# A change to a kernel

A Trainium2 kernel in Tile for eight cores. Each change is traced through the code before it is run; then its result is given, and at the end why.

## The inputs

From the reference program:

~~~python
kernel_name = 'mk_prb_d1_jaxref_r8_286d53'
~~~

The reference program's inputs, by name, type and shape, before any split over the cores:

~~~text
L0_attn_hidden_states: bfloat16 [2, 1024, 256]
L0_attn_Wq: bfloat16 [256, 2048]
L0_attn_Wk: bfloat16 [256, 512]
L0_attn_Wv: bfloat16 [256, 512]
L0_attn_Wo: bfloat16 [2048, 256]
L0_ffn_Wg: bfloat16 [256, 8]
L0_ffn_w1: bfloat16 [8, 256, 1024]
L0_ffn_w2: bfloat16 [8, 1024, 256]
~~~

## The kernel

This version passes the check below.

~~~python
import numpy as np
from concourse import mybir
import concourse.bass as bass
F32 = mybir.dt.float32
BF = mybir.dt.bfloat16
F16 = mybir.dt.float16
I32 = mybir.dt.int32
U32 = mybir.dt.uint32
AF = mybir.ActivationFunctionType
ALU = mybir.AluOpType
AX = mybir.AxisListType
GROUP = [list(range(8))]
EPS = 1e-5
def input_shard_spec():
    e8 = ("core_a", "core_b", "hbm")
    kv = ("core_b", "hbm")
    return {
        "L0_attn_Wq": (None, kv),
        "L0_attn_Wk": (None, kv),
        "L0_attn_Wv": (None, kv),
        "L0_attn_Wo": (kv, None),
        "L0_ffn_w1": (e8, None, None),
        "L0_ffn_w2": (e8, None, None),
    }
def _tables():
    d, n = 128, 1024
    inv = (1.0 / np.float32(10000.0) ** (np.arange(0, d, 2, dtype=np.float32) / np.float32(d))).astype(np.float32)
    f = np.arange(n, dtype=np.float32)[:, None] * inv[None, :]
    c, s = np.cos(f).T, np.sin(f).T
    cos = np.concatenate([c, c], 0).astype(np.float16)
    sin = np.concatenate([-s, s], 0).astype(np.float16)
    return cos, sin
def kernel(tc, ins, outs):
    nc = tc.nc
    x = ins["L0_attn_hidden_states"]
    xf = x.rearrange("b t d -> (b t) d")
    wq_d, wk_d, wv_d, wo_d = (ins["L0_attn_W" + s] for s in "qkvo")
    wg_d, w1_d, w2_d = ins["L0_ffn_Wg"], ins["L0_ffn_w1"], ins["L0_ffn_w2"]
    out = outs[0]
    cos_np, sin_np = _tables()
    cos_d = nc.inline_tensor(cos_np, name="rope_cos")
    sin_d = nc.inline_tensor(sin_np, name="rope_sin")
    pid_s = nc.sync.partition_id()
    pid_v = nc.vector.partition_id()
    nc.scalar.preload_act_table_set("natural_log_exp_and_others")
    with tc.sbuf_pool(name="sb", bufs=1) as sb, tc.sbuf_pool(name="wk", bufs=2) as wkp, \
         tc.psum_pool(name="ps", bufs=2) as ps, tc.tile_pool(name="dr", bufs=1, space=bass.MemoryType.DRAM) as dr:
        FTAG, MB = ("m", 2), 2
        def psS():
            return ps.tile([128, 512], F32, name="S", tag="S", bufs=2)
        def psM(cols=512, dt=F32):
            return ps.tile([128, cols], dt, name="m", tag="m", bufs=MB)
        def psF():
            return ps.tile([128, 512], F32, name=FTAG[0], tag=FTAG[0], bufs=FTAG[1])
        def psG(cols=512, dt=F32):
            return ps.tile([128, cols], dt, name="g", tag="g", bufs=2)
        def psS16(cols, dt):
            return ps.tile([128, cols], dt, name="S", tag="S", bufs=2)
        def psY(cols=258, dt=F32):
            return ps.tile([128, cols], dt, name="y", tag="y", bufs=2)
        xb = sb.tile([128, 8, 256], BF, name="xb")
        xo = sb.tile([128, 2, 256], BF, name="xo")
        xbd = lambda g: xf[bass.ds((pid_s // 4) * 1024 + g * 512, 512), :].rearrange("(n p) d -> p n d", p=128)
        nc.sync.dma_start(out=xb[:, 0:4, :], in_=xbd(0))
        nc.sync.dma_start(out=xo[:], in_=xf[bass.ds(pid_s * 256, 256), :].rearrange("(n p) d -> p n d", p=128))
        nc.sync.dma_start(out=xb[:, 4:8, :], in_=xbd(1))
        wk = sb.tile([128, 2, 128], BF, name="wk")
        nc.scalar.dma_start(out=wk[:], in_=wk_d.rearrange("(k p) e -> p k e", p=128))
        wg = sb.tile([128, 2, 8], BF, name="wg")
        nc.scalar.dma_start(out=wg[:], in_=wg_d.rearrange("(k p) e -> p k e", p=128))
        wq = sb.tile([128, 2, 512], BF, name="wq")
        nc.sync.dma_start(out=wq[:], in_=wq_d.rearrange("(k p) e -> p k e", p=128))
        cos = sb.tile([128, 1024], F16, name="cos")
        sin = sb.tile([128, 1024], F16, name="sin")
        nc.sync.dma_start(out=cos[:], in_=cos_d[:])
        nc.sync.dma_start(out=sin[:], in_=sin_d[:])
        wv = sb.tile([128, 2, 128], BF, name="wv")
        nc.sync.dma_start(out=wv[:], in_=wv_d.rearrange("(k p) e -> p k e", p=128))
        w1 = sb.tile([128, 2, 1024], BF, name="w1")
        w2 = sb.tile([128, 8, 256], BF, name="w2")
        wo = sb.tile([128, 4, 256], BF, name="wo")
        xfin = sb.tile([128, 2, 256], BF, name="xfin")
        xt = x.rearrange("b (c s a) d -> s c a b d", c=8, s=8)
        def late_loads():
            for i in range(2):
                nc.sync.dma_start(out=moe_d[i * 1024:(i + 1) * 1024, :].rearrange("(p n) d -> p (n d)", p=128), in_=zero[:])
            nc.sync.dma_start(out=wo[:], in_=wo_d.rearrange("(k p) f -> p k f", p=128))
            nc.sync.dma_start(out=w1[:], in_=w1_d[0].rearrange("(k p) f -> p k f", p=128))
            nc.sync.dma_start(out=w2[:], in_=w2_d[0].rearrange("(k p) f -> p k f", p=128))
            for c in range(8):
                nc.sync.dma_start(out=xfin[c * 16:(c + 1) * 16], in_=xt[bass.ds(pid_s, 1), c].rearrange("s a b d -> (s a) b d"))
        epst = sb.tile([128, 1], F32, name="epst")
        nc.gpsimd.memset(epst[:], EPS)
        ident = sb.tile([128, 128], BF, name="ident")
        identh = sb.tile([128, 128], F16, name="identh")
        identf = sb.tile([128, 128], F32, name="identf")
        caus = sb.tile([128, 128], BF, name="caus")
        tri = sb.tile([128, 128], BF, name="tri")
        ones = sb.tile([128, 128], BF, name="ones")
        twos = sb.tile([128, 1], BF, name="twos")
        iota_r = sb.tile([128, 128], BF, name="iota_r")
        nc.gpsimd.memset(ones[:], 1.0)
        nc.gpsimd.memset(twos[:], 2.0)
        for t, op in ((ident, ALU.is_equal), (identh, ALU.is_equal), (identf, ALU.is_equal), (caus, ALU.is_ge), (tri, ALU.is_gt)):
            nc.gpsimd.affine_select(t[:], ones[:], pattern=[[1, 128]], compare_op=op, fill=0.0, base=0, channel_multiplier=-1)
        nc.gpsimd.iota(iota_r[:], pattern=[[1, 128]], base=0, channel_multiplier=0, allow_small_or_imprecise_dtypes=True)
        cst = sb.tile([128, 16, 6], BF, name="cst")
        lo_i = sb.tile([128, 3, 16], I32, name="lo_i")
        nc.gpsimd.memset(cst[:], 0.0)
        nc.gpsimd.iota(cst[:, :, 0], pattern=[[128, 16]], base=-4096, channel_multiplier=0, allow_small_or_imprecise_dtypes=True)
        nc.gpsimd.iota(cst[:, :, 1], pattern=[[1, 2], [32, 8]], base=0, channel_multiplier=0, allow_small_or_imprecise_dtypes=True)
        nc.gpsimd.iota(cst[:, :, 2], pattern=[[0, 16]], base=0, channel_multiplier=1, allow_small_or_imprecise_dtypes=True)
        nc.gpsimd.iota(lo_i[:, 0], pattern=[[0, 16]], base=0, channel_multiplier=1)
        nc.vector.tensor_single_scalar(lo_i[:, 1], lo_i[:, 0], 4, ALU.arith_shift_right)
        nc.vector.tensor_single_scalar(lo_i[:, 2], lo_i[:, 0], 15, ALU.bitwise_and)
        nc.vector.tensor_scalar(cst[:, :, 3], lo_i[:, 1], 256.0, -4096.0, ALU.mult, ALU.add)
        nc.vector.tensor_scalar(cst[:, :, 5], lo_i[:, 2], 2.0, None, ALU.mult)
        tieb = sb.tile([128, 8], F32, name="tieb")
        nc.gpsimd.iota(tieb[:], pattern=[[1, 8]], base=0, channel_multiplier=0, allow_small_or_imprecise_dtypes=True)
        iota5 = sb.tile([128, 5], BF, name="iota5")
        nc.gpsimd.iota(iota5[:], pattern=[[1, 5]], base=0, channel_multiplier=0, allow_small_or_imprecise_dtypes=True)
        zero = sb.tile([128, 2048], BF, name="zero")
        nc.gpsimd.memset(zero[:].bitcast(F32), 0.0)
        moe_d = dr.tile([2048, 256], BF, name="moe_d")
        xg = sb.tile([128, 5, 256], BF, name="xg")
        nc.gpsimd.memset(xg[:].bitcast(F32), 0.0)
        z16 = sb.tile([128, 16], F32, name="z16")
        nc.gpsimd.memset(z16[:], 0.0)
        vx = sb.tile([128, 8, 129], BF, name="vx")
        nc.gpsimd.memset(vx[:, :, 128:129], 2.0)
        def after(later, earlier, why):
            tc.add_manual_dep(later.ins, earlier.ins.name, mybir.DependencyInfo(mybir.DependencyClass.NoSync, mybir.DependencyReason.DATA), reason=why)
        def exchange(dst, src, stream, **pat):
            with tc.collective(replica_groups=GROUP, shared_outs=[dst], sems=1, stream=stream) as cc:
                n = cc.remote_dma_broadcast_einops(dst, src, remote_sem=cc.sems[0], **pat)
                return cc.wait_inc(cc.sems[0], n, acquire=[dst])
        def layer_stats(src, n, tag):
            st = sb.tile([128, n, 6], F32, name="st" + tag)
            mv = sb.tile([128, n, 2], F32, name="mv" + tag)
            for i in range(n):
                nc.vector.bn_stats(st[:, i, :], src[:, i, :])
            for i in range(n):
                nc.vector.bn_aggr(mv[:, i, :], st[:, i, :])
            rs = sb.tile([128, n], F32, name="rs" + tag)
            nc.scalar.activation(rs[:], mv[:, :, 1], AF.Ln, bias=epst[:])
            nc.scalar.activation(rs[:], rs[:], AF.Exp, scale=-0.5)
            return mv, rs
        def normalise(dst, src, mv, rs, n, tag, on_act):
            nb = sb.tile([128, n], F32, name="nb" + tag)
            nc.vector.scalar_tensor_tensor(nb[:], mv[:, :, 0], -1.0, rs[:], ALU.mult, ALU.mult)
            for i in range(n):
                if i in on_act:
                    nc.scalar.activation(dst[:, i, :], src[:, i, :], AF.Identity, scale=rs[:, i:i + 1], bias=nb[:, i:i + 1])
                else:
                    nc.vector.tensor_scalar(dst[:, i, :], src[:, i, :], mv[:, i, 0:1], rs[:, i:i + 1], ALU.subtract, ALU.mult)
        def transpose_to(dst, src, t0, ntiles, evac, idt, dt, pst):
            for k in range(2):
                p = pst(1024, dt)
                for i in range(ntiles):
                    nc.tensor.transpose(p[:, i * 128:(i + 1) * 128], src[:, t0 + i, k * 128:(k + 1) * 128], idt[:])
                evac(dst[:, k, t0 * 128:(t0 + ntiles) * 128], p[:, 0:ntiles * 128])
        warm = psY(512)
        for i in range(11):
            nc.tensor.matmul(warm[:], lhsT=ident[:], rhs=ones[:].unsqueeze(1).broadcast_to([128, 4, 128]), start=True, stop=True)
        xn = sb.tile([128, 8, 256], F16, name="xn")
        xnT = sb.tile([128, 2, 1024], F16, name="xnT")
        ek = sb.tile([128, 1024], BF, name="ek")
        l1 = sb.tile([128, 1024], F32, name="l1", tag="l1")
        kb = sb.tile([128, 1024], F16, name="kb")
        ksw = sb.tile([128, 1024], F16, name="ksw")
        kw = sb.tile([128, 1024], F16, name="kw")
        krot = sb.tile([128, 1024], F16, name="krot")
        G = sb.tile([128, 8, 128], F32, name="G", tag="G")
        Gf = G[:].rearrange("p c t -> p (c t)")
        qrot = sb.tile([128, 8, 4, 128], F16, name="qrot")
        eq = sb.tile([128, 8, 4, 128], BF, name="eq")
        qt = sb.tile([128, 8, 4, 128], BF, name="qt")
        rls = sb.tile([128, 8, 4], F32, name="rls")
        rz = sb.tile([128, 40], F32, name="rz")
        rzq = rz[:, 0:32].rearrange("p (c h) -> p c h", c=8)
        rzk = rz[:, 32:40]
        vg = sb.tile([128, 8, 128], BF, name="vg")
        Gm = sb.tile([128, 8], F32, name="Gm")
        D = sb.tile([128, 8, 128], F32, name="D")
        Ep = sb.tile([128, 8, 128], BF, name="Ep")
        En = sb.tile([128, 8, 128], BF, name="En")
        Fd = sb.tile([128, 7], F32, name="Fd")
        Fc = sb.tile([128, 7], F32, name="Fc")
        kt = sb.tile([128, 1024], BF, name="kt")
        ktT = sb.tile([128, 8, 128], BF, name="ktT")
        v3 = lambda a: a.rearrange("p (c t) -> p c t", c=4)
        def proj(p, w, g):
            for k in range(2):
                nc.tensor.matmul(p[:], lhsT=w(k), rhs=xnT[:, k, g * 512:(g + 1) * 512], start=k == 0, stop=k == 1)
        def ln_group(g):
            mvb, rsb = layer_stats(xb[:, g * 4:g * 4 + 4], 4, "b%d" % g)
            normalise(xn[:, g * 4:g * 4 + 4], xb[:, g * 4:g * 4 + 4], mvb, rsb, 4, "b%d" % g, () if g else (1,))
            transpose_to(xnT, xn, g * 4, 4, nc.scalar.copy, identh, F16, psS16)
        def k_group(g):
            ts = slice(g * 512, (g + 1) * 512)
            kp = psY(512)
            proj(kp, lambda k: wk[:, k, :], g)
            nc.vector.tensor_copy(kb[:, ts], kp[:])
            nc.scalar.activation(ek[:, ts], kp[:], AF.Exp)
            nc.sync.dma_start(out=ksw[0:64, ts], in_=kb[64:128, ts])
            nc.sync.dma_start(out=ksw[64:128, ts], in_=kb[0:64, ts])
            nc.scalar.activation(l1[:, ts], ek[:, ts], AF.Ln, bias=1.0)
            nc.vector.tensor_tensor_scan(Gf[:, ts], kp[:], l1[:, ts], 0.0 if g == 0 else Gf[:, 511:512], ALU.add, ALU.subtract)
        def k_rope(g):
            ts = slice(g * 512, (g + 1) * 512)
            (nc.gpsimd if g else nc.vector).tensor_mul(kw[:, ts], kb[:, ts], cos[:, ts])
            nc.vector.tensor_mul(ksw[:, ts], ksw[:, ts], sin[:, ts])
            nc.vector.tensor_add(krot[:, ts], kw[:, ts], ksw[:, ts])
        qbt = {}
        def q_group(g):
            c4 = slice(g * 4, g * 4 + 4)
            ts = slice(g * 512, (g + 1) * 512)
            qbt[g] = qb = sb.tile([128, 4, 512], F16, name="qb%d" % g)
            for hp in range(2):
                qc = wkp.tile([128, 2, 512], F16, name="qc")
                qsw = wkp.tile([128, 2, 512], F16, name="qsw")
                hs = slice(hp * 2, hp * 2 + 2)
                for j in range(2):
                    h = hp * 2 + j
                    qp = psS() if hp else psM()
                    proj(qp, lambda k: wq[:, k, h * 128:(h + 1) * 128], g)
                    nc.scalar.copy(qb[:, h, :], qp[:])
                nc.sync.dma_start(out=qsw[0:64], in_=qb[64:128, hs])
                nc.sync.dma_start(out=qsw[64:128], in_=qb[0:64, hs])
                cs2 = cos[:, ts].unsqueeze(1).broadcast_to([128, 2, 512])
                sn2 = sin[:, ts].unsqueeze(1).broadcast_to([128, 2, 512])
                nc.gpsimd.tensor_mul(qc[:], qb[:, hs], cs2)
                nc.vector.tensor_mul(qsw[:], qsw[:], sn2)
                qo = qrot[:, c4, hs, :].rearrange("p c h t -> p h c t")
                h4 = lambda a: a[:].rearrange("p h (c t) -> p h c t", c=4)
                nc.vector.tensor_add(qo, h4(qc), h4(qsw))
        def v_group(g):
            c4 = slice(g * 4, g * 4 + 4)
            vp = psG()
            for c in range(4):
                for k in range(2):
                    nc.tensor.matmul(vp[:, c * 128:(c + 1) * 128], lhsT=xnT[:, k, (g * 4 + c) * 128:(g * 4 + c + 1) * 128], rhs=wv[:, k, :], start=k == 0, stop=k == 1)
            nc.scalar.copy(vx[:, c4, 0:128], v3(vp[:]))
        def features(g):
            c4 = slice(g * 4, g * 4 + 4)
            ts = slice(g * 512, (g + 1) * 512)
            mp = psG(512)
            for c in range(4):
                nc.tensor.matmul(mp[:, 256 + c:257 + c], lhsT=ek[:, (g * 4 + c) * 128:(g * 4 + c + 1) * 128], rhs=ones[:, 0:1], start=True, stop=True)
            nc.vector.reciprocal(rzk[:, c4], mp[:, 256:260])
            nc.gpsimd.tensor_mul(vg[:, c4], vx[:, c4, 0:128], rzk[:, c4].unsqueeze(2).broadcast_to([128, 4, 128]))
            nc.vector.tensor_copy(Gm[:, c4], G[:, c4, 63])
            nc.gpsimd.tensor_sub(D[:, c4], G[:, c4], Gm[:, c4].unsqueeze(2).broadcast_to([128, 4, 128]))
            nc.scalar.activation(En[:, c4], D[:, c4], AF.Exp, scale=-1.0 / 16)
            nc.vector.tensor_mul(kt[:, ts], ek[:, ts], En[:, c4].rearrange("p c t -> p (c t)"))
            p = mp[:, 0:256].bitcast(BF)
            for c in range(4):
                nc.tensor.transpose(p[:, c * 128:(c + 1) * 128], kt[:, (g * 4 + c) * 128:(g * 4 + c + 1) * 128], ident[:])
            nc.scalar.copy(ktT[:, c4].rearrange("p c d -> p (c d)"), p)
            nc.scalar.activation(Ep[:, c4], D[:, c4], AF.Exp, scale=1.0 / 16)
            for h in range(4):
                nc.scalar.activation(eq[:, c4, h, :], v3(qbt[g][:, h, :]), AF.Exp)
            f = slice(0, 3) if g == 0 else slice(3, 7)
            f1 = slice(f.start + 1, f.stop + 1)
            nc.vector.tensor_sub(Fd[:, f], Gm[:, f1], Gm[:, f])
            nc.scalar.activation(Fc[:, f], Fd[:, f], AF.Exp, scale=1.0 / 16)
            for c in range(4):
                nc.gpsimd.tensor_mul(qt[:, g * 4 + c], eq[:, g * 4 + c], Ep[:, g * 4 + c].unsqueeze(1).broadcast_to([128, 4, 128]))
                for h in range(4):
                    nc.tensor.matmul(mp[:, 260 + c * 4 + h:261 + c * 4 + h], lhsT=eq[:, g * 4 + c, h, :], rhs=twos[:], start=True, stop=True)
            nc.vector.reciprocal(rzq[:, c4].rearrange("p c h -> p (c h)"), mp[:, 260:276])
        lgs = {}
        oh_t = [None]
        def logits():
            mvo, rso = layer_stats(xo, 2, "o")
            xoT = sb.tile([128, 2, 256], BF, name="xoT")
            p = psG(512, BF)
            for k in range(2):
                for n in range(2):
                    nc.tensor.transpose(p[:, k * 256 + n * 128:k * 256 + n * 128 + 128], xo[:, n, k * 128:(k + 1) * 128], ident[:])
            nc.vector.tensor_copy(xoT[:].rearrange("p k t -> p (k t)"), p[:])
            lg = psG(256)
            for n in range(2):
                for k in range(2):
                    nc.tensor.matmul(lg[:, n * 8:n * 8 + 8], lhsT=xoT[:, k, n * 128:(n + 1) * 128], rhs=wg[:, k, 0:8], start=k == 0, stop=k == 1)
            for k in range(2):
                nc.tensor.matmul(lg[:, 16:24], lhsT=ones[:], rhs=wg[:, k, 0:8], start=k == 0, stop=k == 1)
            lgm = sb.tile([128, 2, 8], F32, name="lgm")
            cs = sb.tile([128, 8], F32, name="cs")
            nc.vector.tensor_copy(cs[:], lg[:, 16:24])
            tmp8 = sb.tile([128, 2, 8], F32, name="tmp8")
            for n in range(2):
                nc.vector.scalar_tensor_tensor(tmp8[:, n, :], cs[:], mvo[:, n, 0:1], lg[:, n * 8:n * 8 + 8], ALU.mult, ALU.subtract)
                nc.vector.tensor_scalar(tmp8[:, n, :], tmp8[:, n, :], rso[:, n:n + 1], -1.0, ALU.mult, ALU.mult)
                nc.vector.scalar_tensor_tensor(lgm[:, n, :], tieb[:], -2.0 ** -22, tmp8[:, n, :], ALU.mult, ALU.add)
            lgT = sb.tile([16, 128], F32, name="lgT")
            pt = lg[:, 128:256]
            nc.tensor.transpose(pt[0:16, :], lgm[:].rearrange("p n e -> p (n e)"), identf[:])
            nc.vector.tensor_copy(lgT[:], pt[0:16, :])
            lgs[0] = LGT = sb.tile([16, 8, 128], F32, name="LGT")
            exchange(LGT[:], lgT[:], "lg", repeat="R p t -> S p R t")
        idx = sb.tile([128, 10], U32, name="idx")
        def route():
            LGT = lgs[0]
            rp = psM(256)
            for r in range(8):
                nc.tensor.transpose(rp[:, r * 16:r * 16 + 16], LGT[:, r, :], identf[0:16, 0:16])
            LG = sb.tile([128, 16, 8], F32, name="LG")
            nc.vector.tensor_copy(LG[:].rearrange("p t e -> p (t e)"), rp[:, 0:128])
            m1 = sb.tile([128, 16], F32, name="m1")
            nc.vector.reduce_max(m1[:], LG[:], axis=AX.X)
            eqm = sb.tile([128, 16, 8], F32, name="eqm")
            nc.vector.tensor_tensor(eqm[:], LG[:], m1[:].unsqueeze(2).broadcast_to([128, 16, 8]), ALU.is_equal)
            L2 = sb.tile([128, 16, 8], F32, name="L2")
            nc.vector.scalar_tensor_tensor(L2[:], eqm[:], -1e30, LG[:], ALU.mult, ALU.add)
            m2 = sb.tile([128, 16], F32, name="m2")
            nc.vector.reduce_max(m2[:], L2[:], axis=AX.X)
            sel = sb.tile([128, 16], BF, name="sel")
            nc.vector.tensor_tensor(sel[:], LG[:, :, bass.ds(pid_v, 1)].rearrange("p t e -> p (t e)"), m2[:], ALU.is_ge)
            nc.tensor.matmul(rp[:, 128:144], lhsT=tri[:], rhs=sel[:], start=True, stop=True)
            nc.tensor.matmul(rp[:, 144:160], lhsT=ones[:], rhs=sel[:], start=True, stop=True)
            tot = sb.tile([128, 16], F32, name="tot")
            nc.vector.tensor_copy(tot[:], rp[:, 144:160])
            inc = sb.tile([128, 16], F32, name="inc")
            nc.vector.tensor_tensor_scan(inc[:], tot[:], z16[:], 4096.0, ALU.add, ALU.add)
            pos = sb.tile([128, 16], F32, name="pos")
            nc.vector.tensor_sub(pos[:], inc[:], tot[:])
            nc.vector.tensor_add(pos[:], pos[:], rp[:, 128:144])
            posi = sb.tile([128, 16], I32, name="posi")
            nc.vector.scalar_tensor_tensor(posi[:], sel[:], -4096.0, pos[:], ALU.mult, ALU.add)
            rgi = sb.tile([128, 2, 16], I32, name="rgi")
            nc.vector.tensor_single_scalar(rgi[:, 0], posi[:], 127, ALU.bitwise_and)
            nc.vector.tensor_single_scalar(rgi[:, 1], posi[:], 7, ALU.arith_shift_right)
            rg = sb.tile([128, 2, 16], F32, name="rg")
            nc.vector.tensor_copy(rg[:], rgi[:])
            gm = sb.tile([128, 16, 5], BF, name="gm")
            nc.vector.tensor_tensor(gm[:], iota5[:].unsqueeze(1).broadcast_to([128, 16, 5]),
                                    rg[:, 1].unsqueeze(2).broadcast_to([128, 16, 5]), ALU.is_equal)
            oh_t[0] = oh = sb.tile([128, 16, 128], BF, name="oh")
            for n in range(16):
                nc.vector.tensor_scalar(oh[:, n, :], iota_r[:], rg[:, 0, n:n + 1], None, ALU.is_equal)
            Rr = sb.tile([128, 16, 6, 5], BF, name="Rr")
            nc.vector.tensor_tensor(Rr[:], gm[:].unsqueeze(2).broadcast_to([128, 16, 6, 5]),
                                    cst[:].unsqueeze(3).broadcast_to([128, 16, 6, 5]), ALU.mult)
            ip = rp[:, 160:170]
            for n in range(16):
                for k in range(3):
                    nc.tensor.matmul(ip, lhsT=oh[:, n, :], rhs=Rr[:, n, 2 * k:2 * k + 2, :].rearrange("p a b -> p (a b)"), start=n == 0 and k == 0, stop=n == 15 and k == 2)
            nc.vector.tensor_scalar_add(idx[:], ip, 4096.0)
            for s in range(5):
                nc.gpsimd.indirect_dma_start(out=xg[:, s, :], out_offset=None, in_=xf, in_offset=bass.IndirectOffsetOnAxis(ap=idx[:, s:s + 1], axis=0), oob_is_err=False)
        part = sb.tile([128, 8, 256], BF, name="part")
        Sp = sb.tile([128, 8, 128], BF, name="Sp")
        gnt, ynt = {}, {}
        Tc = [None]
        def states(g):
            U = psG()
            n = 4 if g == 0 else 3
            for c in range(n):
                nc.tensor.matmul(U[:, c * 128:(c + 1) * 128], lhsT=ktT[:, g * 4 + c, :], rhs=vg[:, g * 4 + c, :], start=True, stop=True)
            for c in range(g * 4, g * 4 + n):
                u = U[:, (c % 4) * 128:(c % 4 + 1) * 128]
                T = wkp.tile([128, 128], F32, name="T")
                if c == 0:
                    nc.vector.tensor_copy(T[:], u)
                else:
                    nc.vector.scalar_tensor_tensor(T[:], Tc[0][:], Fc[:, c - 1:c], u, ALU.mult, ALU.add)
                if c == 4:
                    nc.scalar.activation(Sp[:, c], Tc[0][:], AF.Copy, scale=Fc[:, c - 1:c])
                if c != 3:
                    nc.scalar.activation(Sp[:, c + 1], T[:], AF.Copy, scale=Fc[:, c:c + 1])
                Tc[0] = T
        def gla(c):
            qc = qt[:, c].rearrange("p h t -> p (h t)")
            a = psG()
            nc.tensor.matmul(a[:], lhsT=kt[:, c * 128:(c + 1) * 128], rhs=qc, start=True, stop=True)
            Am = wkp.tile([128, 4, 128], BF, name="Am")
            nc.vector.scalar_tensor_tensor(Am[:], a[:].rearrange("p (h t) -> p h t", h=4), rzk[:, c:c + 1], caus[:].unsqueeze(1).broadcast_to([128, 4, 128]), ALU.mult, ALU.mult)
            go = psG()
            for h in range(4):
                nc.tensor.matmul(go[:, h * 128:(h + 1) * 128], lhsT=Am[:, h, :], rhs=vx[:, c, 0:128], start=True, stop=c == 0)
                if c > 0:
                    nc.tensor.matmul(go[:, h * 128:(h + 1) * 128], lhsT=qt[:, c, h, :], rhs=Sp[:, c], start=False, stop=True)
            gnt[c] = gn = wkp.tile([128, 4, 128], BF, name="gn", bufs=4)
            nc.vector.tensor_mul(gn[:], go[:].rearrange("p (h d) -> p h d", h=4), rzq[:, c].unsqueeze(2).broadcast_to([128, 4, 128]))
        def soft(c):
            PT = wkp.tile([128, 8, 512], BF, name="PT")
            qr = qrot[:, c].rearrange("p h t -> p (h t)")
            for i in [c] + list(range(c)):
                s = psS()
                nc.tensor.matmul(s[:], lhsT=krot[:, i * 128:(i + 1) * 128], rhs=qr, start=True, stop=True)
                nc.scalar.activation(PT[:, i, :], s[:], AF.Exp, scale=128 ** -0.5)
                if i == c:
                    nc.gpsimd.affine_select(PT[:, c, :], PT[:, c, :], pattern=[[0, 4], [1, 128]], compare_op=ALU.is_ge, fill=0.0, base=0, channel_multiplier=-1)
            ynt[c] = yn = wkp.tile([128, 4, 128], BF, name="yn", bufs=3)
            for hp in range(2):
                y = psY()
                for j in range(2):
                    h = hp * 2 + j
                    order = [0, c] + list(range(1, c)) if c else [0]
                    for n, i in enumerate(order):
                        nc.tensor.matmul(y[:, j * 129:j * 129 + 129], lhsT=PT[:, i, h * 128:(h + 1) * 128], rhs=vx[:, i, :], start=n == 0, stop=n == c)
                y2 = y[:].rearrange("p (b d) -> p b d", b=2)
                rl = rls[:, c, hp * 2:hp * 2 + 2]
                nc.vector.reciprocal(rl, y2[:, :, 128])
                nc.vector.tensor_mul(yn[:, hp * 2:hp * 2 + 2], y2[:, :, 0:128], rl.unsqueeze(2).broadcast_to([128, 2, 128]))
        def fin(c):
            of = psF()
            o, w = of[:, 0:256].bitcast(BF), of[:, 256:512]
            f4 = lambda t: t[:].rearrange("p h d -> p (h d)")
            on = ynt[c]
            (nc.vector if c > 5 else nc.gpsimd).tensor_add(f4(on), f4(on), f4(gnt[c]))
            for h in range(4):
                nc.tensor.transpose(o[:, h * 128:(h + 1) * 128], on[:, h, :], ident[:])
            oT = wkp.tile([128, 4, 128], BF, name="oT")
            nc.scalar.copy(oT[:].rearrange("p h t -> p (h t)"), o)
            for h in range(4):
                nc.tensor.matmul(w, lhsT=oT[:, h, :], rhs=wo[:, h, :], start=h == 0, stop=h == 3)
            nc.scalar.copy(part[:, c, :], w)
        hT = sb.tile([128, 8, 640], BF, name="hT")
        def moe_in():
            mvg, rsg = layer_stats(xg, 5, "g")
            xgn = sb.tile([128, 5, 256], F16, name="xgn")
            normalise(xgn, xg, mvg, rsg, 5, "g", (1, 4))
            xgT = sb.tile([128, 2, 640], F16, name="xgT")
            transpose_to(xgT, xgn, 0, 5, nc.scalar.copy, identh, F16, psM)
            gl = psM(40)
            for s in range(5):
                for k in range(2):
                    nc.tensor.matmul(gl[:, s * 8:s * 8 + 8], lhsT=xgT[:, k, s * 128:(s + 1) * 128], rhs=wg[:, k, 0:8], start=k == 0, stop=k == 1)
            gl3 = gl[:, 0:40].rearrange("p (s e) -> p s e", s=5)
            gx = sb.tile([128, 5], F32, name="gx")
            nc.vector.reduce_max(gx[:], gl3, axis=AX.X)
            ge = sb.tile([128, 5, 8], F32, name="ge")
            nc.vector.tensor_sub(ge[:], gl3, gx[:].unsqueeze(2).broadcast_to([128, 5, 8]))
            nc.scalar.activation(ge[:], ge[:], AF.Exp)
            gs = sb.tile([128, 5], F32, name="gs")
            nc.vector.reduce_sum(gs[:], ge[:], axis=AX.X)
            nc.vector.reciprocal(gs[:], gs[:])
            gate = sb.tile([128, 5], F32, name="gate")
            nc.vector.tensor_mul(gate[:], gs[:], ge[:, :, bass.ds(pid_v, 1)].rearrange("p s e -> p (s e)"))
            return xgT, gate
        def moe_up(xgT, f0):
            for f in range(f0, f0 + 4):
                s = psM(512)
                for k in range(2):
                    nc.tensor.matmul(s[:], lhsT=w1[:, k, f * 128:(f + 1) * 128], rhs=xgT[:, k, 0:512], start=k == 0, stop=k == 1)
                if f % 2:
                    nc.vector.tensor_scalar_max(hT[:, f, 0:512], s[:], 0.0)
                else:
                    nc.scalar.activation(hT[:, f, 0:512], s[:], AF.Relu)
            s = psM(512)
            for f in range(4):
                for k in range(2):
                    nc.tensor.matmul(s[:, f * 128:(f + 1) * 128], lhsT=w1[:, k, (f0 + f) * 128:(f0 + f + 1) * 128], rhs=xgT[:, k, 512:640], start=k == 0, stop=k == 1)
            nc.vector.tensor_scalar_max(hT[:, f0:f0 + 4, 512:640], s[:].rearrange("p (f t) -> p f t", f=4), 0.0)
        eo = sb.tile([128, 5, 256], BF, name="eo")
        scat = []
        def moe_down(gate, s0, n):
            e = psM(512)
            for s in range(s0, s0 + n):
                o = e[:, (s - s0) * 256:(s - s0 + 1) * 256]
                for f in range(8):
                    nc.tensor.matmul(o, lhsT=hT[:, f, s * 128:(s + 1) * 128], rhs=w2[:, f, :], start=f == 0, stop=f == 7)
                nc.scalar.activation(eo[:, s, :], o, AF.Copy, scale=gate[:, s:s + 1])
                d = nc.gpsimd.indirect_dma_start(out=moe_d[:, :], out_offset=bass.IndirectOffsetOnAxis(ap=idx[:, 5 + s:6 + s], axis=0), in_=eo[:, s, :], in_offset=None, oob_is_err=False)
                for b in scat:
                    tc.declare_no_dep(d.ins, b.ins, reason="distinct rows")
                scat.append(d)
        mo = sb.tile([128, 8, 512], BF, name="mo")
        pin = sb.tile([128, 8, 256], BF, name="pin", tag="G")
        t4 = sb.tile([128, 4, 512], BF, name="t4", tag="l1")
        acc = sb.tile([128, 512], BF, name="acc")
        f2 = sb.tile([128, 2, 2, 256], BF, name="f2")
        res = sb.tile([128, 512], BF, name="res")
        res2 = sb.tile([32, 514], BF, name="res2")
        pin2 = sb.tile([128, 2, 256], BF, name="pin2")
        selb = sb.tile([128, 2, 48], BF, name="selb")
        nc.gpsimd.memset(selb[:], 0.0)
        for b in range(2):
            with nc.allow_low_precision("zeros and ones"):
                nc.vector.reduce_sum(selb[:, b, 16:32], ident[:, b * 64:b * 64 + 64].rearrange("p (j a) -> p a j", j=4), axis=AX.X)
        fint = sb.tile([128, 8, 514], BF, name="fint")
        def send(c0, n):
            if (c0, n) == (6, 2):
                return exchange(pin2[:], part[:, c0:c0 + n, :], "part%d" % c0, rearrange="R (S a) c f -> S (R a) c f")
            r = slice(c0 * 16, (c0 + n) * 16)
            exchange(pin[r], part[:, c0:c0 + n, :], "part%d" % c0, rearrange="R (S a) c f -> S (c a) R f")
        def moe_sum():
            nc.vector.tensor_add(t4[:], mo[:, 0:4], mo[:, 4:8])
            nc.vector.tensor_add(t4[:, 0:2], t4[:, 0:2], t4[:, 2:4])
            nc.vector.tensor_add(t4[:, 0], t4[:, 0], t4[:, 1])
            nc.vector.tensor_add(acc[:], t4[:, 0], xfin[:].rearrange("p b d -> p (b d)"))
        def finish(c0, n):
            r = slice(c0 * 16, (c0 + n) * 16)
            last = (c0, n) == (6, 2)
            rs = res2[:] if last else res[r]
            if last:
                p = psM(512)
                for b in range(2):
                    o = p[0:16 * n, b * 256:(b + 1) * 256]
                    nc.tensor.matmul(o, lhsT=ident[:, c0 * 16:(c0 + n) * 16], rhs=acc[:, b * 256:(b + 1) * 256], start=True, stop=False)
                    for c in range(n):
                        nc.tensor.matmul(o, lhsT=selb[:, b, 16 - 16 * c:48 - 16 * c], rhs=pin2[:, c, :], start=False, stop=c == n - 1)
                    (nc.vector.tensor_copy if b else nc.scalar.copy)(rs[:, b * 256:(b + 1) * 256], o)
            else:
                p4 = pin[r].rearrange("p (b j) f -> p b j f", b=2)
                nc.vector.tensor_add(f2[r], p4[:, :, 0:2], p4[:, :, 2:4])
                nc.vector.tensor_add(f2[r, :, 0], f2[r, :, 0], f2[r, :, 1])
                nc.vector.tensor_add(rs.rearrange("p (b f) -> p b f", b=2), acc[r].rearrange("p (b f) -> p b f", b=2), f2[r, :, 0])
            w = 514 if last else 512
            fv = fint[:, c0:c0 + n, 0:w]
            exchange(fv, rs[:, 0:w], "res%d" % c0, repeat="R (c a) f -> S (R a) c f", sizes=dict(c=n))
            for b in range(2):
                o5 = out[b].rearrange("(c p) d -> p c d", p=128)
                (nc.sync if b == 0 else nc.scalar).dma_start(out=o5[:, c0:c0 + n, :], in_=fv[:, :, b * 256:(b + 1) * 256])
        bad = sb.tile([128, 1], BF, name="bad")
        def checks():
            ok = sb.tile([128, 88], F32, name="ok")
            d2 = D[:, :, 0:128:127].rearrange("p c t -> p t c")
            ok2 = ok[:, 72:88].rearrange("p (t c) -> p t c", t=2)
            for o, v, lo, hi in ((ok[:, 0:32], rls[:].rearrange("p c h -> p (c h)"), 1e-34, 1e32), (ok[:, 32:72], rz[:], 1e-10, 1e10), (ok2, d2, -288.0, 288.0)):
                nc.vector.tensor_single_scalar(o, v, lo, ALU.is_ge)
                nc.vector.scalar_tensor_tensor(o, v, hi, o, ALU.is_le, ALU.mult)
            okm = sb.tile([128, 1], F32, name="okm")
            nc.vector.tensor_reduce(okm[:], ok[:], axis=AX.X, op=ALU.min)
            nc.vector.tensor_scalar(bad[:], okm[:], -1.0, 1.0, ALU.mult, ALU.add)
            p = psM(256)
            nc.tensor.matmul(p[:, 0:1], lhsT=ones[:], rhs=bad[:], start=True, stop=True)
            nc.vector.tensor_scalar_min(res2[:, 512:514], p[0:32, 0:1].broadcast_to([32, 2]), 1.0)
        def exact():
            flat = lambda t: t[:].rearrange("p a b -> p (a b)")
            flat4 = lambda t: t[:].rearrange("p a b c -> p (a b c)")
            decay = flat(t4).bitcast(F32)
            kF = flat(D)
            qF = flat(qbt[0]).bitcast(F32)
            tmp = flat(qbt[1]).bitcast(F32)
            ks, qs, vT = kt, eq, ek
            win = flat(oh_t[0])[:, 0:256]
            bt = flat(Ep)[:, 0:512]
            S = flat(xn).bitcast(F32)[:, 0:512]
            Sc = flat(w1).bitcast(F32)[:, 0:128]
            prod = flat(w2).rearrange("p (h t) -> p h t", h=4)
            oT = flat4(qt).rearrange("p (h t) -> p h t", h=4)
            sc = flat(hT).bitcast(F32)[:, 0:1024]
            P = flat(hT)[:, 2048:3072]
            PTx = flat(hT)[:, 3072:4096]
            sm = sb.tile([128, 8], F32, name="sm")
            halves = (slice(0, 512), slice(512, 1024))
            def rope(dst, w):
                for g, ts in enumerate(halves):
                    p, r = psM(512), psM(512)
                    for k in range(2):
                        nc.tensor.matmul(p[:], lhsT=w(k), rhs=xnT[:, k, ts], start=k == 0, stop=k == 1)
                    for u in range(2):
                        for k in range(2):
                            nc.tensor.matmul(r[u * 64:u * 64 + 64, :], lhsT=w(k)[:, 64 - u * 64:128 - u * 64], rhs=xnT[:, k, ts], start=k == 0, stop=k == 1)
                    nc.vector.tensor_mul(tmp[:, ts], r[:], sin[:, ts])
                    nc.vector.tensor_mul(dst[:, ts], p[:], cos[:, ts])
                    nc.vector.tensor_add(dst[:, ts], dst[:, ts], tmp[:, ts])
                    if dst is kF:
                        nc.vector.tensor_scalar(tmp[:, ts], p[:], -1.0, None, ALU.mult)
                        nc.vector.tensor_tensor(tmp[:, ts], tmp[:, ts], p[:], ALU.min)
                        nc.scalar.activation(tmp[:, ts], tmp[:, ts], AF.Exp)
                        nc.scalar.activation(tmp[:, ts], tmp[:, ts], AF.Ln, bias=1.0)
                        nc.vector.scalar_tensor_tensor(tmp[:, ts], p[:], 0.0, tmp[:, ts], ALU.min, ALU.subtract)
                        nc.scalar.activation(decay[:, ts], tmp[:, ts], AF.Exp, scale=1.0 / 16)
            def feature(dst, w, c):
                p = psM(256)
                for k in range(2):
                    nc.tensor.matmul(p[:, 0:128], lhsT=xnT[:, k, c * 128:(c + 1) * 128], rhs=w(k), start=k == 0, stop=k == 1)
                nc.vector.reduce_max(sm[:, 0:1], p[:, 0:128], axis=AX.X)
                nc.vector.tensor_scalar(sm[:, 1:2], sm[:, 0:1], -1.0, None, ALU.mult)
                nc.scalar.activation(tmp[:, 0:128], p[:, 0:128], AF.Exp, bias=sm[:, 1:2])
                nc.vector.reduce_sum(sm[:, 2:3], tmp[:, 0:128], axis=AX.X)
                nc.vector.reciprocal(sm[:, 2:3], sm[:, 2:3])
                nc.vector.tensor_scalar(P[:, 0:128], tmp[:, 0:128], sm[:, 2:3], None, ALU.mult)
                t = p[:, 128:192].bitcast(BF)
                nc.tensor.transpose(t, P[:, 0:128], ident[:])
                nc.vector.tensor_copy(dst, t)
            nc.gpsimd.memset(win, 0.0)
            nc.gpsimd.memset(win[:, 127:128], 1.0)
            nc.gpsimd.memset(Sc, 0.0)
            wkh = lambda k: wk[:, k, :]
            rope(kF, wkh)
            for c in range(8):
                feature(ks[:, c * 128:(c + 1) * 128], wkh, c)
                for h in range(4):
                    feature(qs[:, c, h, :], lambda k: wq[:, k, h * 128:(h + 1) * 128], c)
            for g, ts in enumerate(halves):
                p = psM(512)
                for k in range(2):
                    nc.tensor.matmul(p[:], lhsT=wv[:, k, :], rhs=xnT[:, k, ts], start=k == 0, stop=k == 1)
                nc.vector.tensor_copy(vT[:, ts], p[:])
            for g, ts in enumerate(halves):
                acc4 = [psS(), psS(), psY(512), psY(512)]
                for a in acc4:
                    nc.tensor.matmul(a[:], lhsT=win[:, 128:256], rhs=vT[:, ts], start=True, stop=False)
                with tc.For_i(0, 128, 1) as dv:
                    vb = psM(512)
                    nc.tensor.matmul(vb[:], lhsT=ident[:, bass.ds(dv, 1)].broadcast_to([128, 128]), rhs=vT[:, ts], start=True, stop=True)
                    nc.vector.tensor_mul(bt, ks[:, ts], vb[:])
                    nc.vector.tensor_tensor_scan(S, decay[:, ts], bt, Sc[:, bass.ds(dv, 1)], ALU.mult, ALU.add)
                    nc.vector.tensor_copy(Sc[:, bass.ds(dv, 1)], S[:, 511:512])
                    for h in range(4):
                        nc.vector.tensor_mul(prod[:, h, :].rearrange("p (c t) -> p c t", c=4), qs[:, g * 4:g * 4 + 4, h, :], S.rearrange("p (c t) -> p c t", c=4))
                        nc.tensor.matmul(acc4[h][:], lhsT=win[:, bass.ds(127 - dv, 128)], rhs=prod[:, h, :], start=False, stop=False)
                for a in acc4:
                    nc.tensor.matmul(a[:], lhsT=win[:, 128:256], rhs=vT[:, ts], start=False, stop=True)
                for h in range(4):
                    nc.vector.tensor_scalar(oT[:, h, ts], acc4[h][:], 0.5, None, ALU.mult)
            for h in range(4):
                rope(qF, lambda k: wq[:, k, h * 128:(h + 1) * 128])
                for c in range(8):
                    for ts in halves:
                        p = psM(512)
                        nc.tensor.matmul(p[:], lhsT=qF[:, c * 128:(c + 1) * 128], rhs=kF[:, ts], start=True, stop=True)
                        nc.scalar.activation(sc[:, ts], p[:], AF.Copy, scale=128 ** -0.5)
                    nc.gpsimd.affine_select(sc, sc, pattern=[[-1, 1024]], compare_op=ALU.is_ge, fill=-3e38, base=c * 128, channel_multiplier=1)
                    nc.vector.reduce_max(sm[:, 0:1], sc, axis=AX.X)
                    nc.vector.tensor_scalar(sm[:, 1:2], sm[:, 0:1], -1.0, None, ALU.mult)
                    nc.scalar.activation(sc, sc, AF.Exp, bias=sm[:, 1:2])
                    nc.vector.reduce_sum(sm[:, 2:3], sc, axis=AX.X)
                    nc.vector.reciprocal(sm[:, 2:3], sm[:, 2:3])
                    nc.vector.tensor_scalar(P, sc, sm[:, 2:3], 0.5, ALU.mult, ALU.mult)
                    p = psS16(1024, BF)
                    for i in range(8):
                        nc.tensor.transpose(p[:, i * 128:(i + 1) * 128], P[:, i * 128:(i + 1) * 128], ident[:])
                    nc.vector.tensor_copy(PTx, p[:])
                    y = psY()
                    for i in range(8):
                        nc.tensor.matmul(y[:, 0:128], lhsT=vx[:, i, 0:128], rhs=PTx[:, i * 128:(i + 1) * 128], start=i == 0, stop=i == 7)
                    oc = oT[:, h, c * 128:(c + 1) * 128]
                    nc.vector.tensor_add(oc, oc, y[:, 0:128])
            for c in range(8):
                w = psM(256)
                for h in range(4):
                    nc.tensor.matmul(w[:], lhsT=oT[:, h, c * 128:(c + 1) * 128], rhs=wo[:, h, :], start=h == 0, stop=h == 3)
                nc.scalar.copy(part[:, c, :], w[:])
        def guard():
            p = psM(256)
            nc.tensor.matmul(p[0:1, 0:1], lhsT=ones[:, 0:1], rhs=fint[:, 7, 512:513], start=True, stop=True)
            flag = sb.tile([1, 1], I32, name="flag")
            nc.vector.tensor_copy(flag[:], p[0:1, 0:1])
            f = nc.values_load(flag[0:1, 0:1], min_val=0, max_val=128)
            with tc.If(f > 0):
                exact()
                send(0, 8)
                finish(0, 8)
        ln_group(0)
        k_group(0)
        q_group(0)
        logits()
        ln_group(1)
        k_group(1)
        k_rope(0)
        q_group(1)
        with tc.high_priority():
            route()
        v_group(0)
        soft(0)
        k_rope(1)
        late_loads()
        features(0)
        soft(1)
        states(0)
        gla(0)
        soft(2)
        gla(1)
        fin(0)
        v_group(1)
        gla(2)
        fin(1)
        soft(3)
        gla(3)
        fin(2)
        features(1)
        with tc.high_priority():
            xgT, gate = moe_in()
        soft(4)
        states(1)
        fin(3)
        for f in (0, 4):
            moe_up(xgT, f)
        send(0, 4)
        gla(4)
        for s, n in ((0, 2), (2, 2), (4, 1)):
            moe_down(gate, s, n)
        exchange(mo[:], moe_d[:, :].rearrange("(s p b) d -> s p (b d)", s=8, b=2), "moe", rearrange="R S p f -> S p R f")
        soft(5)
        gla(5)
        fin(4)
        gla(6)
        soft(6)
        fin(5)
        send(4, 2)
        moe_sum()
        finish(0, 4)
        gla(7)
        soft(7)
        fin(6)
        fin(7)
        send(6, 2)
        finish(4, 2)
        checks()
        finish(6, 2)
        guard()
~~~

## The check

Each version is built for the chip and then run in the instruction-level simulator with its race detector on. The run must end, and the outputs must be finite and agree with the reference within bounds. A version can fail by a data race, a semaphore race, a deadlock, NaN or inf, wrong values, a read of memory that it has not written, or a refusal by the build. The simulator fills memory that was never written with NaN and refuses most reads of bytes that still belong to an earlier tile. Tile gives a tile its slot at its first write; tiles of one tag take their slots in the order in which the code first writes them, while other ready work may be reordered; a deadlock over slots is found when the kernel is built.

## Change 1, to the kernel above

~~~diff
--- before.py
+++ after.py
@@ -549,7 +549,7 @@
             halves = (slice(0, 512), slice(512, 1024))
             def rope(dst, w):
                 for g, ts in enumerate(halves):
-                    p, r = psM(512), psM(512)
+                    p, r = psM(512), psS()
                     for k in range(2):
                         nc.tensor.matmul(p[:], lhsT=w(k), rhs=xnT[:, k, ts], start=k == 0, stop=k == 1)
                     for u in range(2):
@@ -674,19 +674,19 @@
         soft(3)
         gla(3)
         fin(2)
-        features(1)
         with tc.high_priority():
             xgT, gate = moe_in()
+        for f in (0, 4):
+            moe_up(xgT, f)
+        fin(3)
+        send(0, 4)
+        features(1)
         soft(4)
         states(1)
-        fin(3)
-        for f in (0, 4):
-            moe_up(xgT, f)
-        send(0, 4)
-        gla(4)
         for s, n in ((0, 2), (2, 2), (4, 1)):
             moe_down(gate, s, n)
         exchange(mo[:], moe_d[:, :].rearrange("(s p b) d -> s p (b d)", s=8, b=2), "moe", rearrange="R S p f -> S p R f")
+        gla(4)
         soft(5)
         gla(5)
         fin(4)
@@ -694,7 +694,7 @@
         soft(6)
         fin(5)
         send(4, 2)
-        moe_sum()
+        m = moe_sum()
         finish(0, 4)
         gla(7)
         soft(7)
~~~

### Trace

1. The diff, hunk by hunk.
 - `rope` in `exact()`: `r` moves from PSUM tag "m" to tag "S", still 128x512 F32, one bank.
 - Main order: `features(1)` moves behind `moe_in`, both `moe_up` calls, `fin(3)` and `send(0, 4)`; `gla(4)` moves behind the three `moe_down` calls and the `moe` exchange. This touches tags g, m, S, T, yn, gn and the SBUF tag "G".
 - `m = moe_sum()` binds None to an unused name.

2. `r` on "S". Tags S, m, g and y have 2 buffers of one bank each, 8 banks in all, so nothing grows. `r` still takes its two start/stop groups on partitions 0-63 and 64-127, and VectorE reads it in `tensor_mul(tmp[:, ts], r[:], sin[:, ts])`, one PSUM input as before. The `rope(kF, wkh)` call ends before `acc4 = [psS(), psS(), psY(512), psY(512)]`.

3. Can `r` be asked for while `acc4` holds both S slots? `rope(qF, ...)` is called after the g loop, whose last reads of `acc4` are `nc.vector.tensor_scalar(oT[:, h, ts], acc4[h][:], 0.5, ...)`. Inside the h loop, `p = psS16(1024, BF)` is 2048 bytes, one bank, read into `PTx` before the next trip. Slots rotate without a cycle.

4. Data for the moved calls. `moe_up` reads `xgT` from `moe_in`, and `w1` from `late_loads`, both earlier in code. `fin(3)` reads `ynt[3]` and `gnt[3]`, set by `soft(3)` and `gla(3)`, also earlier. `send(0, 4)` reads `part[:, 0:4]`; `fin(0)` to `fin(3)` all precede it. `soft(4)` needs `krot`, `qrot` and `vx[:, 4]`, the last from `v_group(1)`.

5. `states(1)` reads `ktT`, `vg` for chunks 4-6 and `Fc[:, 3:6]`; `features(1)` writes chunks 4-7 and `Fc[:, 3:7]` before it. `gla(4)` reads `Sp[:, 4]`, written by `if c == 4: nc.scalar.activation(Sp[:, c], Tc[0][:], ...)` in `states(1)`, plus `kt`, `qt`, `rzk` of chunk 4. Every name is written before its read in code order.

6. Rotating tags. Tag g keeps its order: `gla(3)` a and go, `features(1)` mp, `states(1)` U, `gla(4)` a and go. Tag m now runs `fin(2)`, `moe_in`, four `moe_up` tiles plus a tail tile twice, `fin(3)`, then `moe_down`; each is drained by a copy or activation needing no later m tile. The `yn` of `soft(4)` reuses `soft(1)`'s slot (bufs=3), freed by `fin(1)`; `gn` of `gla(4)` reuses that of `gla(0)`, freed by `fin(0)`. T is used only by `states`.

7. SBUF tag "G": `pin = sb.tile(..., tag="G")` shares one slot with `G`. The first write of `pin` is the exchange in `send(0, 4)`, and `features(1)`, now later in code, still reads `G` in `nc.vector.tensor_copy(Gm[:, c4], G[:, c4, 63])` and the `tensor_sub` into `D`. Are those bytes overwritten first? `G` was first written by the scan in `k_group(0)`; its release depends on all its accessors, so it includes these two reads. `pin` cannot hold the slot earlier, and `exchange` names it as `shared_outs=[dst]`, so a peer's write falls under the acquire of that tile.

8. Does that become a slot cycle? `send(0, 4)` waits for `features(1)`'s two reads. Those need `G`, a g slot for `mp`, `ek`, `vx` and `qbt[1]`; none comes from `pin` or anything behind the send. `mp` waits only on `gla(3)`'s tiles. Ready work may pass the blocked send, so the wait ends. The cost is that the early send is really held behind `features(1)`. Whether a collective holds back later work is not shown in the printed lines.

9. `t4` on tag "l1": first write in `moe_sum`, after `l1`'s last reader, the scan of `k_group(1)`; unchanged. `moe_down` before `gla(4)` shares no tile with it; the scatter still precedes the `moe` exchange through `moe_d`.

10. Forecast: the data order holds and the PSUM rotations are acyclic. The riskiest access is the write of `pin` over `G`, closed by the release of `G`, which waits for `tensor_sub(D[:, c4], G[:, c4], ...)`. The residual risk is a build-time slot deadlock if the scheduler cannot pass the blocked send. A pass is the likelier result.

Verdict before the run: it passes the check (chance of passing: 62 in 100).

### Result

The version passed the check.

## Why change 1 passed

A near version deadlocked:

~~~text
concourse.bass_interp.DeadlockException: Deadlock detected!
Tile m_1505 (needed by I-1508, InstMatmult from kernel.py::557) is waiting for a slot of tag 'm' (without tag= or offset=, a tile's tag is its name) of pool 'ps' (bufs=1); all of that tag's slots are held by m_1504.
If the tiles on a line above must be live at the same time, raise bufs= for their tag or give some of them another tag.
Core 0, ins I-1509, InstMatmult from kernel.py::557 deadlocked waiting for instruction I-1508, InstMatmult from kernel.py::557 to start in instruction I-1509
[cut]
~~~

From that version to this one:

~~~diff
--- before.py
+++ after.py
@@ -46,5 +46,5 @@
     with tc.sbuf_pool(name="sb", bufs=1) as sb, tc.sbuf_pool(name="wk", bufs=2) as wkp, \
          tc.psum_pool(name="ps", bufs=2) as ps, tc.tile_pool(name="dr", bufs=1, space=bass.MemoryType.DRAM) as dr:
-        FTAG, MB = ("f", 1), 1
+        FTAG, MB = ("m", 2), 2
         def psS():
             return ps.tile([128, 512], F32, name="S", tag="S", bufs=2)
@@ -550,5 +550,5 @@
             def rope(dst, w):
                 for g, ts in enumerate(halves):
-                    p, r = psM(512), psM(512)
+                    p, r = psM(512), psS()
                     for k in range(2):
                         nc.tensor.matmul(p[:], lhsT=w(k), rhs=xnT[:, k, ts], start=k == 0, stop=k == 1)
@@ -675,17 +675,17 @@
         gla(3)
         fin(2)
-        features(1)
         with tc.high_priority():
             xgT, gate = moe_in()
+        for f in (0, 4):
+            moe_up(xgT, f)
+        fin(3)
+        send(0, 4)
+        features(1)
         soft(4)
         states(1)
-        fin(3)
-        for f in (0, 4):
-            moe_up(xgT, f)
-        send(0, 4)
-        gla(4)
         for s, n in ((0, 2), (2, 2), (4, 1)):
             moe_down(gate, s, n)
         exchange(mo[:], moe_d[:, :].rearrange("(s p b) d -> s p (b d)", s=8, b=2), "moe", rearrange="R S p f -> S p R f")
+        gla(4)
         soft(5)
         gla(5)
@@ -695,5 +695,5 @@
         fin(5)
         send(4, 2)
-        moe_sum()
+        m = moe_sum()
         finish(0, 4)
         gla(7)
~~~

The rule, from the message, is that tiles of one tag which must be live together need as many slots as there are tiles. It bites in `rope` inside `exact()`, where `p` and `r` are live together. For `dst is kF` the cycle is one of data. `tensor_scalar(tmp[:, ts], p[:], -1.0, ...)` reads `p`, but must follow the `tensor_add` that consumes `tmp`, which `tensor_mul(tmp[:, ts], r[:], sin[:, ts])` made from `r`. So `p` cannot be released before `r` has been filled.

The near version had `FTAG, MB = ("f", 1), 1` and `p, r = psM(512), psM(512)`. The message says that `m_1505`, needed by the matmul I-1508, waits while the only slot of tag 'm' is held by `m_1504`; line 557 is the matmul into `r`, so these are `r` and `p`, and `rope(kF, wkh)` is the first call that asks for both. The build of that version gives no program.

Here two lines each break the cycle: `MB` is 2, and `r` comes from `psS()`, which has two slots of its own. The kernel before the change was protected by `MB = 2` alone, with both tiles on "m". PSUM stays at four tags of two banks, eight in all. No run of `psS()` with `MB` at 1 is shown.

On a chip. No chip run of this version is shown, and a pass in the simulator leaves that open.

The trace in hindsight. The forecast was right. Steps 2 and 3 carry it: two buffers per tag, and no S slot held by `acc4` when `rope` runs. They never set out that `p` and `r` must be live together.

Step 5 is false in "`Fc[:, 3:6]`": `scale=Fc[:, c:c + 1]` at c = 6 makes `states(1)` read columns 3 to 6, `Fc[:, 3:7]`, all written by `features(1)`.

Step 7 is false in "so a peer's write falls under the acquire of that tile": `acquire=[dst]` orders only this core's later accesses; peers are held back by the collective's ready signals.

Step 6 is false in "each is drained by a copy or activation": `gl` is read by `reduce_max` and `tensor_sub`, and several `moe_up` tiles by `tensor_scalar_max`. None of these needs a later m tile, so its conclusion stands.

Step 8 is false in "Those need `G`, a g slot for `mp`, `ek`, `vx` and `qbt[1]`": the copy into `Gm` and the `tensor_sub` into `D` take only `G` and `Gm` as inputs. It also left open whether a collective holds later work: `cc.wait_inc` by default holds no engine, and the pass settles that no such deadlock arises in this build.

To carry over. When a change moves one of two PSUM tiles to another tag or alters a tag's `bufs`, count the tiles of each tag that must be live together and check whether the first one's last reader depends on the second.
